# A change to a kernel

A Trainium2 kernel in raw Bass. Each change is traced through the code before it is run; then its result is given, and at the end why.

## The inputs

From the reference program:

~~~python
kernel_name = 'mk_flamingo_gated_d1_seqx_r8_0825c8'
~~~

The reference program's inputs, by name, type and shape:

~~~text
x: float32 [16, 64, 256]
ctx_1024: float32 [16, 64, 128]
g_xattn: float32 [1]
g_ffn: float32 [1]
L0_xattn_Wq: float32 [256, 2048]
L0_xattn_Wk: float32 [128, 2048]
L0_xattn_Wv: float32 [128, 2048]
L0_xattn_Wo: float32 [2048, 256]
L0_xattn_gq: float32 [128]
L0_xattn_gk: float32 [128]
L0_ffn_ln1_w: float32 [256]
L0_ffn_ln2_w: float32 [256]
L0_ffn_wq: float32 [256, 2048]
L0_ffn_wk: float32 [256, 2048]
L0_ffn_wv: float32 [256, 2048]
L0_ffn_wo: float32 [2048, 256]
L0_ffn_gate_w: float32 [16, 256]
L0_ffn_eg_w: float32 [16, 176, 256]
L0_ffn_eu_w: float32 [16, 176, 256]
L0_ffn_ed_w: float32 [16, 256, 176]
L0_ffn_sg_w: float32 [352, 256]
L0_ffn_su_w: float32 [352, 256]
L0_ffn_sd_w: float32 [256, 352]
~~~

## The kernel

This version passes the check below. Parts that the changes do not touch are left out, as marked.

~~~python
from contextlib import ExitStack
import concourse.bass as bass
from concourse import mybir
F32 = mybir.dt.float32
F32R = mybir.dt.float32r
ALU = mybir.AluOpType
ACT = mybir.ActivationFunctionType
AX = mybir.AxisListType.X
P = 128
LN_EXP = "natural_log_exp_and_others"
SEQ = 64
HALVES = 2
class Counter:
    def __init__(self, sem):
        self.sem, self.n = sem, 0
    def mark(self, instruction):
        instruction.then_inc(self.sem, 1)
        self.n += 1
# ... lines 19 to 22 left out
    def __init__(self, plan, kind, half, offset, j=0):
        self.plan, self.kind, self.half, self.offset, self.j = plan, kind, half, offset, j
        self.count = plan.counts[kind]
        self.i = j * 2 + offset
        before = half * self.count + offset
        self.parity = before % 2
        self.pair = j + before // 2
        self.static = isinstance(j, int)
        self.first = self.static and self.i == 0
        self.last = self.static and self.i == self.count - 1
        self.very_first = self.first and half == 0
# ... lines 34 to 43 left out
    def prev(self):
        if not self.first:
            return Unit(self.plan, self.kind, self.half, self.offset - 1, self.j)
        return self.plan.last_of(self.stage_number - 1)
# ... lines 48 to 56 left out
        self.plan, self.kind, self.half, self.i = plan, kind, half, i
        self.count = plan.counts[kind]
        self.n = half * self.count + i + 1
        self.first, self.last = i == 0, i == self.count - 1
        self.very_first = self.first and half == 0
        self.stage_number = plan.stages.index((kind, half))
        self.needs_tokens, self.tokens_number = self.first, self.stage_number + 1
        self.deferred = not (self.last and half == HALVES - 1)
# ... lines 65 to 69 left out
    def prev(self):
        if not self.first:
            return Pair(self.plan, self.kind, self.half, self.i - 1)
        return self.plan.last_of(self.stage_number - 1) if self.stage_number else None
    def of(self, h):
        return 2 * (self.n - 1) + h + 1
class Plan:
    def __init__(self, stages, counts, straight, pieces):
        self.stages, self.counts, self.straight, self.pieces = stages, counts, straight, pieces
    def unit(self, stage_number, i):
        kind, half = self.stages[stage_number]
# ... lines 81 to 85 left out
    def piece(self, u, slot=0):
# ... lines 87 to 102 left out
def plan_of(heads, chunks, shared_chunks):
# ... lines 104 to 113 left out
    beside_pairs("a", 1, ("y", 0), stats=(1, 2), rough=(1, 1), norm=(2, 2), sums=(3, 0), root=(3, 1), scale=(4, 2),
                 turn=(5, 0))
# ... lines 116 to 122 left out
    stages = [(kind, half) for kind in "abm" for half in range(HALVES)]
    return Plan(stages, {"a": pairs, "b": pairs, "m": chunks}, chunks - shared_chunks - 1, pieces)
def flamingo_layer(nc, x, ctx_t, ctx, head_a, head_b, pair_v, chunk_m, small, out, shared_units):
    TOK, D = x.shape
    H = head_a.shape[0]
    C = ctx_t.shape[0]
    CH = chunk_m.shape[0]
    E = 16
# ... lines 131 to 133 left out
    HT = TOK // HALVES
    NT = HT // P
    KD = D // P
    SPB = P // SEQ
# ... lines 138 to 141 left out
    GROUP = 32
    QUADS = P // GROUP
    G = 2 * NT
# ... lines 145 to 149 left out
    PAIR = 2 * P
# ... lines 151 to 153 left out
    SM_ID = SM_GATE + KD * E
# ... lines 155 to 157 left out
    with ExitStack() as stack:
        def sb(name, shape, dt=F32):
            return stack.enter_context(nc.sbuf_tensor(name, shape, dt))
# ... lines 161 to 165 left out
        ident = sm[:, SM_ID:SM_ID + P]
# ... lines 167 to 184 left out
        raw_b2 = [sb(f"raw_b2_{p}", [P, B2]) for p in range(2)]
# ... lines 186 to 191 left out
        wo_hi, wo_lo = halves_of("wo", [P, D])
# ... lines 193 to 195 left out
        sq_q, sq_k = sb("sq_q", [P, 2, HT]), sb("sq_k", [P, 2, HT])
        qt, kt = sb("qt", [P, 2, HT]), sb("kt", [P, 2, HT])
        vs = [sb(f"vs{p}", [P, NT, PAIR]) for p in range(2)]
# ... lines 199 to 205 left out
        attn = sb("attn", [P, G, SEQ])
        rows_t = sb("rows_t", [P, NT, 2, SEQ])
        pv_hi, pv_lo = sb("pv_hi", [P, 2, HT], F32R), sb("pv_lo", [P, 2, HT], F32R)
        half_wide = [a[:].rearrange("p g k -> p (g k)")[:, 0:HT // 2] for a in (ln_k, r_k)]
        gs, gu = ln_k[:].rearrange("p g k -> p (g k)"), r_k[:].rearrange("p g k -> p (g k)")
        hh = raw_a[:, 0:HT]
        unit_w = [sb(f"unit_w{h}", [P, GROUPS, HT]) for h in range(HALVES)]
        bn = sb("bn", [P, NT, 6])
        mv = sb("mv", [P, NT, 2])
# ... lines 215 to 221 stand in the diff
        pair1, pair2 = (a[:].rearrange("p h (a e f) -> p (h a) e f", e=E, f=E) for a in (sq_q, sq_k))
        cw = sb("cw", [P, NT, E, UNITS])
        acc = [psum("acc0"), psum("acc1")]
        bank_q, bank_k, bank_v = psum("bank_q"), psum("bank_k"), psum("bank_v")
        bank_s, bank_t, bank_p = psum("bank_s"), psum("bank_t"), psum("bank_p")
        ld_small, ld_rest, ld_ctx, ld_gates = sem("ld_small"), sem("ld_rest"), sem("ld_ctx"), sem("ld_gates")
        ld_ctxt = [sem(f"ld_ctxt{h}") for h in range(HALVES)]
        ld_x = [[sem(f"ld_x{h}_{t}") for t in range(NT)] for h in range(HALVES)]
# ... lines 230 to 232 left out
        ld_b2 = [sem(f"ld_b2_{p}") for p in range(2)]
# ... lines 234 to 238 left out
            return {n: sem(f"{tag}_{n}") for n in names.split()}
        A = stage_sems("a", "wq_hi wq_lo wk_hi wk_lo q_done k_done sq_q sq_k qt kt scores raw scaled max "
# ... lines 241 to 247 stand in the diff
        pe_gate = sem("pe_gate")
        pe_cw = sem("pe_cw")
        tok_ready, first_tokens = sem("tok_ready"), sem("first_tokens")
        cw_ready = sem("cw_ready")
        var_ready, eps_ready, rough = sem("var_ready"), sem("eps_ready"), sem("rough")
# ... lines 253 to 258 left out
        ctxt_hi_ready, ctxt_lo_ready = sem("ctxt_hi_ready"), sem("ctxt_lo_ready")
        down_part, wo_part = sem("down_part"), sem("wo_part")
# ... lines 261 to 298 stand in the diff
        @block.sync
        def _(sp):
# ... lines 301 to 306 left out
            def load_b2(u, h):
                sp.dma_start(raw_b2[h][:], head_b[2 * u.i + h, :, B1:B1 + B2]).then_inc(ld_b2[h], 16)
            def load_v(u):
                sp.dma_start(raw_v[:], pair_v[u.i]).then_inc(ld_v, 16)
            def load_m1(u):
                sp.dma_start(raw_m1[u.parity][:], chunk_m[bass.ds(u.i, 1), :, 0:M1].rearrange("h p n -> p (h n)")).then_inc(ld_m1[u.parity], 16)
            def load_m2(u):
                sp.dma_start(raw_m2[u.parity][:], chunk_m[bass.ds(u.i, 1), :, M1:M1 + M2].rearrange("h p n -> p (h n)")).then_inc(ld_m2[u.parity], 16)
# ... lines 315 to 389 left out
        def _(pe):
            def project(bank, w_hi, w_lo, m_hi, m_lo, chunks=KD, ks=None):
                ks = ks or range(chunks)
                n = 3 * ks[0]
                for k in ks:
                    cols = slice(k * P, (k + 1) * P)
# ... lines 396 to 403 left out
            def await_acc(u, bank):
                if u.stage_number:
                    if u.kind == "m" and u.half:
                        pe.wait_ge(out_ready, bank + 1)
                    else:
                        pe.wait_ge(acc_free, 2 * u.stage_number - 1 + bank)
# ... lines 410 to 422 left out
            def output(u, h):
                if u.kind == "a":
                    pe.wait_ge(A["pv_lo"], QUADS * u.n)
                    if u.weighs_values:
# ... lines 427 to 437 stand in the diff
                add_output(u, 1, wo_hi[1][:], wo_lo[1][:], slice(NT // 2, NT)).then_inc(B["wo_done"], 1)
            def output_chunk(u):
                pe.wait_ge(M["wd_lo"], u.done())
                for tiles_of, number in u.parts(NT):
                    pe.wait_ge(M["hh_lo"], number)
                    last = add_output(u, u.parity, wo_hi[u.parity][:], wo_lo[u.parity][:], tiles_of)
                last.then_inc(M["down"], 1)
            def project_gate(u):
                if u.needs_tokens:
                    pe.wait_ge(xt_lo_ready, KD * u.tokens_number)
                if not u.in_first_pair:
                    pe.wait_ge(M["silu"], u.done(2))
                pe.wait_ge(M["wg_lo"], u.done())
                project(gate_bank(u), wq_hi[u.parity], wq_lo[u.parity], tokens_hi(u), tokens_lo(u)).then_inc(M["g_done"], 1)
            def project_up(u, ks=range(KD)):
                if not u.in_first_pair:
                    pe.wait_ge(M["hh"], u.done(2))
                pe.wait_ge(M["wu_lo"], u.done())
                last = project(up_bank(u), wk_hi[u.parity], wk_lo[u.parity], tokens_hi(u), tokens_lo(u), ks=ks)
                if ks[-1] == KD - 1:
                    last.then_inc(M["u_done"], 1)
            def project_queries(u, h):
                stage = stages[u.kind]
                if u.needs_tokens and not h:
                    pe.wait_ge(xt_lo_ready, KD * u.tokens_number)
                if u.kind == "b" and h:
                    pe.wait_ge(B["qt"], u.of(0))
                pe.wait_ge(stage["wq_lo"], u.of(h))
                project(query_bank(u, h), wq_hi[h], wq_lo[h], tokens_hi(u), tokens_lo(u)).then_inc(stage["q_done"], 1)
# ... lines 467 to 474 stand in the diff
                    if u.needs_tokens and not h:
                        pe.wait_ge(ctxt_lo_ready, u.half + 1)
                    toks = slice(u.half * HT, (u.half + 1) * HT)
                    last = project(bank, wk_hi[h], wk_lo[h], lambda k: ctxt_hi[:, toks], lambda k: ctxt_lo[:, toks], 1)
                else:
                    last = project(bank, wk_hi[h], wk_lo[h], tokens_hi(u), tokens_lo(u))
                last.then_inc(stage["k_done"], 1)
            def project_values(u, second_tiles):
                pe.wait_ge(B["wv_lo"], u.n)
                if second_tiles:
                    pe.wait_ge(B["vs"], 2 * u.n - 1)
                for b in range(NT // 2):
                    t = b + second_tiles * (NT // 2)
                    n = 0
                    for k in range(KD):
                        x_hi, x_lo = (x[u.half][:, k, t * P:(t + 1) * P] for x in (xt_hi, xt_lo))
                        cols = slice(k * PAIR, (k + 1) * PAIR)
                        for m, w in ((x_hi, wv_hi), (x_hi, wv_lo), (x_lo, wv_hi)):
                            last = nc.tensor.matmul(bank_v[:, b * PAIR:(b + 1) * PAIR], m, w[:, cols],
# ... lines 494 to 496 left out
            def value_out(u):
                pe.wait_ge(A["kt"], u.of(1) + 2)
                for h in range(2):
                    pe.wait_ge(ld_a2[h], 16 * u.n)
                    last = nc.tensor.matmul(bank_k[:, h * D:(h + 1) * D], raw_a2[h][:, AV:AV + C], raw_a2[h][:, AO:AO + D],
                                            start=True, stop=True)
                last.then_inc(A["vo_done"], 1)
# ... lines 504 to 514 stand in the diff
                if not u.very_first:
# ... lines 516 to 522 stand in the diff
                pe.wait_ge(stage["kt"], u.of(1))
                if u.kind == "b":
                    pe.wait_ge(B["qt"], u.of(1))
                if u.kind == "a":
                    pe.wait_ge(A["qt_1"], u.n)
                    for g in range(G):
# ... lines 529 to 554 stand in the diff
                pe.wait_ge(A["attn_t"], u.n)
                turned = rows_t[:].rearrange("p t h q -> p (t h q)").rearrange("p (b n k q) -> p n k b q", n=2, k=2, q=GROUP)
                for n in range(2):
                    for k in range(2):
                        at = ((u.half * 2 + n) * 2 + k) * C
                        for j in range(QUADS):
                            rows = slice(j * GROUP, (j + 1) * GROUP)
                            last = nc.tensor.matmul(context_of(u, j)[:, :, n, :], ctx_sb[rows, at:at + C],
                                                    turned[rows, n, k], start=k == 0, stop=k == 1)
                last.then_inc(A["pv_done"], 1)
# ... lines 565 to 581 stand in the diff
                for k, bank in enumerate(banks):
                    for t in range(NT):
                        last = nc.tensor.transpose(bank[:, t * P:(t + 1) * P], hn[:, t, k * P:(k + 1) * P], ident)
# ... lines 585 to 592 stand in the diff
                if piece == "logits":
                    pe.wait_ge(xt_ready, step[1] + 1)
                    pe.wait_ge(xt_lo_ready, KD * (PREP[step] + 1))
                    for t in range(NT):
                        for k in range(KD):
                            for j in range(0, P, GROUP):
                                last = nc.tensor.matmul(turn_banks(u)[1][j:j + GROUP, t * E:(t + 1) * E],
# ... lines 600 to 614 left out
            def turned_tokens(u):
                piece, step = piece_at(u)
                return [(xt_lo_ready, KD * (PREP[step] + 1))] if piece == "turn" else []
# ... lines 618 to 631 stand in the diff
                scores(u)
                if prev:
# ... lines 634 to 646 left out
                else:
                    pe.wait_ge(A["pv_lo"], QUADS * (prev.n - 1) + 1)
# ... lines 649 to 662 left out
                else:
                    project_queries(nxt, 1)
                    project_values(nxt, False)
                    pe.wait_ge(B["kt"], nxt.of(0))
# ... lines 667 to 669 left out
                    pe.wait_ge(A["pv_lo"], QUADS * u.n)
            def self_pair(u):
# ... lines 672 to 675 left out
                if nxt.kind == "b":
                    project_queries(nxt, 0)
# ... lines 678 to 691 stand in the diff
                    project_keys(nxt, 1)
                    project_values(nxt, True)
# ... lines 694 to 698 left out
            def chunk(u):
                prev, nxt = u.prev(), u.next()
# ... lines 701 to 706 stand in the diff
                elif nxt:
                    project_up(nxt)
                late = piece_at(u)[0] == "turn"
# ... lines 710 to 721 left out
            def project_first_queries(u):
                pe.wait_ge(A["wq_lo"], u.of(0))
                pe.wait_ge(xt_hi_ready, KD)
                for k in range(KD):
                    cols = slice(k * P, (k + 1) * P)
# ... lines 727 to 748 left out
        def _(act_e):
# ... lines 750 to 780 left out
            def prepare(u, slot=0):
                piece, step = piece_at(u, slot)
# ... lines 783 to 811 left out
            def take_k(u, h):
                stage, bank = stages[u.kind], key_bank(u, h)
# ... lines 814 to 818 left out
            def take_v(u, second_tiles):
                act_e.wait_ge(B["v_done"], 2 * u.n - (not second_tiles))
                if u.n > 2:
                    act_e.wait_ge(B["pv_done"], u.n - 2)
                at = second_tiles * (NT // 2)
                nc.scalar.activation(vs[u.n % 2][:, at:at + NT // 2, :], bank_v[:].rearrange("p (t n) -> p t n", n=PAIR),
                                     ACT.Copy).then_inc(B["vs"], 1)
            def log_q(u):
                act_e.wait_ge(A["ssq"], u.n)
                nc.scalar.activation(ln_q[:], ssq[:], ACT.Ln).then_inc(A["ln_q"], 1)
# ... lines 829 to 836 left out
                nc.scalar.activation(half_wide[1], half_wide[0], ACT.Exp, scale=-0.5).then_inc(A["r_k"], 1)
            def exponentials(u):
# ... lines 839 to 857 stand in the diff
                nc.scalar.activation(wk_hi[h][:, 0:P], raw_a1[h][:, AK:AK + P], ACT.Copy).then_inc(A["wk_hi"], 1)
            def take_value_out(u):
                act_e.wait_ge(A["vo_done"], u.n)
                nc.scalar.activation(vo_hi[:, 2 * u.i:2 * u.i + 2, :], bank_k[:].rearrange("p (h n) -> p h n", h=2),
                                     ACT.Copy).then_inc(A["vo_hi"], 1)
            def gate(u):
                act_e.wait_ge(M["g_done"], u.done())
                if not u.very_first:
                    act_e.wait_ge(M["weighted"], u.done(1))
                nc.scalar.activation(gs, gate_bank(u)[:], ACT.Silu).then_inc(M["silu"], 1)
            def split_hidden(u):
                if u.in_first_pair:
                    act_e.wait_ge(B["wo_done"], plan.last_of(u.stage_number - 1).of(u.i))
                else:
                    act_e.wait_ge(M["down"], u.done(2))
                for part, number in u.parts(HT):
                    act_e.wait_ge(M["hh"], number)
                    nc.scalar.activation(pv_hi[:, u.parity, part], hh[:, part], ACT.Copy).then_inc(M["hh_hi"], 1)
# ... lines 876 to 910 left out
            def self_pair(u):
# ... lines 912 to 916 left out
                exponentials(u)
                if nxt.kind == "b":
# ... lines 919 to 934 stand in the diff
                    act_e.wait_ge(B["wo_done"], plan.last_of(u.stage_number - 1).of(u.i))
                else:
                    act_e.wait_ge(M["down"], u.done(2))
                act_e.wait_ge(ld_m2[u.parity], u.loads())
                nc.scalar.activation(wo_hi[u.parity][:], raw_m2[u.parity][:], ACT.Copy).then_inc(M["wd_hi"], 1)
            def split_up(u, used):
                act_e.wait_ge(B["k_done"] if u.in_first_pair else M["u_done"], used)
                act_e.wait_ge(ld_m1[u.parity], u.loads())
                nc.scalar.activation(wk_hi[u.parity][:], raw_m1[u.parity][:, MU:MU + D], ACT.Copy).then_inc(M["wu_hi"], 1)
# ... lines 944 to 995 left out
        def _(v):
# ... lines 997 to 1011 left out
            def prepare_piece(piece, step, u=None, between=None):
# ... lines 1013 to 1067 left out
                if piece == "logits":
                    v.wait_ge(pe_gate, half + 1)
                    logits = turn_banks(u)[1][:, 0:NT * E].rearrange("p (t e) -> p t e", e=E)
# ... lines 1071 to 1089 left out
                if piece == "weights":
                    link(nc.vector.tensor_reduce(rmax[:, 3, :], rt[:, 5], AX, ALU.add))
                    link(nc.vector.reciprocal(rmax[:, 1, :], rmax[:, 3, :]))
                    nc.vector.tensor_tensor(cw[:], rt[:, 5].unsqueeze(3).to_broadcast([P, NT, E, UNITS]),
                                            per_expert(rmax[:, 1, :]).unsqueeze(3).to_broadcast([P, NT, E, UNITS]),
                                            ALU.mult).then_inc(cw_ready, 1)
                if piece == "blend":
                    link(nc.vector.scalar_tensor_tensor(xs[:, half], ys[:, half], tg[:, 1:2], xs[:, half],
                                                        ALU.mult, ALU.add))
# ... lines 1099 to 1118 stand in the diff
                return ap.rearrange("p (a g) k -> p a g k", a=2)
            def mask_rest():
                v.wait_ge(ld_rest, 16)
                rest = by_part(sc[:])[:, 0, :, GROUP:SEQ]
                mask = sm[:, SM_MASK:SM_MASK + GROUP].unsqueeze(1).to_broadcast([P, G // 2, GROUP])
                link(nc.vector.tensor_scalar(rest, mask, 0.0, -1e30, ALU.mult, ALU.add))
            def scale_scores(u):
                stage = stages[u.kind]
                found = groups(bank_s[:])
                if u.kind == "a":
                    v.wait_ge(A["r_k"], u.n)
                v.wait_ge(stage["scores"], u.n)
# ... lines 1131 to 1139 left out
                else:
                    for part in range(2):
                        seen = (part + 1) * GROUP
                        mask = sm[:, SM_MASK + SEQ - seen:SM_MASK + SEQ].unsqueeze(1).to_broadcast([P, G // 2, seen])
                        scaled = nc.vector.scalar_tensor_tensor(by_part(sc[:])[:, part, :, 0:seen],
                                                                by_part(found)[:, part, :, 0:seen], SCALE, mask,
                                                                ALU.mult, ALU.add)
                    scaled.then_inc(B["scaled"], 1)
            def take_max(u):
                stage = stages[u.kind]
                v.wait_ge(stage["scaled"], u.n)
                nc.vector.tensor_reduce(sc_max[:], sc[:], AX, ALU.max).then_inc(stage["max"], 1)
            def subtract_max(u):
                stage = stages[u.kind]
                v.wait_ge(stage["max"], u.n)
                nc.vector.tensor_tensor(sc_sub[:], sc[:], sc_max[:].unsqueeze(2).to_broadcast([P, G, SEQ]),
                                        ALU.subtract).then_inc(stage["sub"], 1)
            def normalise(u):
                stage = stages[u.kind]
                v.wait_ge(stage["exp"], u.n)
                nc.vector.tensor_reduce(ex_sum[:], ex[:], AX, ALU.add).then_inc(stage["sum"], 1)
                v.wait_ge(stage["sum"], u.n)
                nc.vector.reciprocal(ex_inv[:], ex_sum[:]).then_inc(stage["inv"], 1)
                v.wait_ge(stage["inv"], u.n)
# ... lines 1164 to 1174 stand in the diff
                    nc.vector.tensor_tensor(qt[:, 0], query_bank(u, 0)[:], gqk[:].to_broadcast([P, HT]), ALU.mult)\
                        .then_inc(A["qt"], 1)
                else:
                    v.wait_ge(B["q_done"], u.of(h))
                    nc.vector.tensor_copy(qt[:, h], query_bank(u, h)[:]).then_inc(B["qt"], 1)
            def split_queries(u, h, user):
                if user:
                    v.wait_ge(stages[user.kind]["q_done"], user.of(h))
                if u.kind == "a":
                    v.wait_ge(ld_a1[h], 16 * u.n)
                    nc.vector.tensor_copy(wq_hi[h][:], raw_a1[h][:, AQ:AQ + D]).then_inc(A["wq_hi"], 1)
                elif u.kind == "b":
                    v.wait_ge(ld_b1[h], 16 * u.n)
                    nc.vector.tensor_copy(wq_hi[h][:], raw_b1[h][:, 0:D]).then_inc(B["wq_hi"], 1)
                else:
                    v.wait_ge(ld_m1[h], 16)
                    nc.vector.tensor_copy(wq_hi[h][:], raw_m1[h][:, MG:MG + D]).then_inc(M["wg_hi"], 1)
            def split_keys(u, h, user):
                if user and u.kind != "m":
                    v.wait_ge(stages[user.kind]["k_done"], user.of(h))
                if u.kind == "a":
                    nc.vector.tensor_copy(wk_hi[h][:, 0:P], raw_a1[h][:, AK:AK + P]).then_inc(A["wk_hi"], 1)
                elif u.kind == "b":
                    nc.vector.tensor_copy(wk_hi[h][:], raw_b1[h][:, D:2 * D]).then_inc(B["wk_hi"], 1)
            def split_gate(u):
                v.wait_ge(M["g_done"], u.done(2))
                v.wait_ge(ld_m1[u.parity], u.loads())
                nc.vector.tensor_copy(wq_hi[u.parity][:], raw_m1[u.parity][:, MG:MG + D]).then_inc(M["wg_hi"], 1)
            def split_values(u):
                if u.n > 1:
# ... lines 1205 to 1215 stand in the diff
                nc.vector.tensor_tensor(vo_lo[:, two, :], bank_k[:].rearrange("p (h n) -> p h n", h=2), vo_hi[:, two, :],
                                        ALU.subtract).then_inc(A["vo_lo"], 1)
            def weigh_gate(u):
# ... lines 1219 to 1224 left out
                v.wait_ge(M["silu"], u.done())
                nc.vector.tensor_tensor(gu, gs, weights, ALU.mult).then_inc(M["weighted"], 1)
            def multiply_up(u):
                v.wait_ge(M["weighted"], u.done())
                v.wait_ge(M["u_done"], u.done())
                if not u.very_first:
                    v.wait_ge(M["hh_hi"], u.done(1))
# ... lines 1232 to 1238 left out
            def read_acc(last):
                kind, half = last.kind, last.half
                by_bank = kind == "b" and half == HALVES - 1
                for b in range(2):
# ... lines 1243 to 1247 left out
                    part = acc[b][:].rearrange("p (t d) -> p t d", d=D)
# ... lines 1249 to 1255 left out
                    gate = tg[:, 0:1] if kind == "a" else tg[:, 1:2]
# ... lines 1257 to 1298 left out
            def self_pair(u):
                prev, nxt = u.prev(), u.next()
                after = nxt.next()
                if u.very_first:
# ... lines 1303 to 1316 stand in the diff
                if early:
                    prepare_piece(*piece_at(u), u)
# ... lines 1319 to 1326 stand in the diff
                    take_q(nxt, 1)
                if nxt.kind == "m":
                    weigh_gate(nxt)
                if not u.deferred:
# ... lines 1331 to 1385 left out
        def _(pool):
# ... lines 1387 to 1419 left out
            def split_out(u, h):
                pool.wait_ge(B["wo_hi"], u.of(h))
                rest(wo_lo[h][:], raw_b2[h][:], wo_hi[h][:], B["wo_lo"])
# ... lines 1423 to 1466 left out
                run_units(pool, kind, half, bodies[kind])
_INS = ["x", "ctx_t", "ctx", "head_a", "head_b", "pair_v", "chunk_m", "small"]
# ... lines 1469 to 1476 stand in the diff
    def in_heads(w, chunks):
        h = w.shape[1] // P
        return w.reshape(chunks, P, h, P).transpose(2, 1, 0, 3).reshape(h, P, chunks * P)
    def out_heads(w):
        return w.reshape(-1, P, w.shape[1])
    wv_t = a["L0_xattn_Wv"].reshape(C, -1, P).transpose(1, 2, 0)
# ... lines 1483 to 1488 left out
    E, I, _ = a["L0_ffn_eg_w"].shape
# ... lines 1490 to 1494 left out
    gate = in_chunks(a["L0_ffn_eg_w"], a["L0_ffn_sg_w"])
# ... lines 1496 to 1506 left out
        np.eye(P, dtype=f), mask, np.broadcast_to(tie, (P, E * E))], axis=1)
    ctx_pairs = ctx.reshape(HALVES, 2, 4, 2, SEQ // 2, C).transpose(2, 4, 0, 1, 3, 5).reshape(P, -1)
    return {"x": x, "ctx_t": ctx.T, "ctx": ctx_pairs, "head_a": head_a, "head_b": head_b, "pair_v": pair_v, "chunk_m": chunk_m, "small": small}
def kernel(**inputs):
# ... lines 1511 to 1513 left out
    laid = {k: np.ascontiguousarray(v) for k, v in lay_out(inputs, np).items()}
    nc = bacc.Bacc("TRN2", target_bir_lowering=False, num_devices=1)
    aps = [nc.dram_tensor(f"in_{n}", laid[n].shape, mybir.dt.from_np(laid[n].dtype), kind="ExternalInput").ap() for n in _INS]
# ... lines 1517 to 1520 stand in the diff
~~~

## The check

Each version is built for the chip and then run in the instruction-level simulator with its race detector on. The run must end, and the outputs must be finite and agree with the reference within bounds. A version can fail by a data race, a semaphore race, a deadlock, NaN or inf, wrong values, a read of memory that it has not written, or a refusal by the build. The simulator fills memory that was never written with NaN and refuses most reads of bytes that still belong to an earlier tile.

## Change 1, to the kernel above

~~~diff
--- before.py
+++ after.py
@@ -215,7 +215,7 @@
         ms = sb("ms", [P, NT])
         st = sb("st", [P, 8, NT])
         sums_t = sb("sums_t", [P, HT // 2])
-        eps_var, eps_q, ssq = sb("eps_var", [P, HALVES, NT]), sb("eps_q", [P, G // 2]), sb("ssq", [P, G])
+        eps_var, ssq = sb("eps_var", [P, HALVES, NT]), sb("ssq", [P, G])
         junk = sb("junk", [P, D])
         rt = sb("rt", [P, 6, NT, E])
         rmax = sb("rmax", [P, 4, NT])
@@ -241,7 +241,7 @@
                        "sub exp sum inv norm attn_t vo_done vo_hi vo_lo ssk_done ssq_done ssq ln_q qt_1 "
                        "ln_k r_k r_q pv_done pv_hi pv_lo wo_done")
         B = stage_sems("b", "wq_hi wq_lo wk_hi wk_lo wv_hi wv_lo wo_hi wo_lo q_done k_done v_done qt kt vs scores scaled "
-                       "max sub exp sum inv norm t_done attn_t pv_done pv_hi pv_lo wo_done")
+                       "max sub exp sum inv norm attn_t pv_done pv_hi pv_lo wo_done")
         M = stage_sems("m", "wg_hi wg_lo wu_hi wu_lo wd_hi wd_lo g_done u_done silu weighted hh hh_hi hh_lo down")
         dve, act = Counter(sem("dve_step")), Counter(sem("act_step"))
         pe_tr = sem("pe_tr")
@@ -261,38 +261,41 @@
         out_ready = sem("out_ready")
         def groups(ap):
             return ap.rearrange("p (g k) -> p g k", k=SEQ)
-        def quads(ap):
-            return ap.rearrange("p h (n j q) -> p h n j q", j=QUADS, q=SEQ)
-        def by_tile(ap):
-            return ap.rearrange("p (h n q) -> p h n q", h=2, q=SEQ)
+        def keys_of(ap, j):
+            return ap.rearrange("p h (n j k) -> p h n j k", j=QUADS, k=SEQ)[:, :, :, j, :]
+        def tokens_of(ap, j):
+            return ap.rearrange("p h (t j q) -> p h t j q", j=QUADS, q=GROUP)[:, :, :, j, :]
+        def queries_at(n, part, j):
+            at = (n * 2 + part) * P + j * GROUP
+            return slice(at, at + GROUP)
         stages = {"a": A, "b": B, "m": M}
         plan = plan_of(H, CH, SHARED)
         STAGES = plan.stages
         PREP = {(step, half): n for n, (step, half) in enumerate((s_, h_) for s_ in "xyt" for h_ in range(HALVES))}
         piece_at, run_units = plan.piece, plan.run
         def turn_banks(u):
-            return (bank_t, bank_p) if u.kind == "a" else (bank_p, bank_s if u.kind == "b" else bank_t)
+            return (bank_t, bank_p) if u.kind == "a" else (bank_p, bank_t)
         def query_bank(u, h):
             return bank_v if u.kind == "a" and h else bank_q
-        def by_sequence(ap, row):
-            return ap.rearrange("p h (n r q) -> p h n r q", r=SPB, q=SEQ)[:, :, :, row, :]
-        def value_bank(h):
-            return (bank_p, bank_t)[h]
+        def head_bank(u, j):
+            return (bank_k, bank_v if u.deferred else bank_q, bank_p, bank_t)[j]
         def context_bank(u, j):
             return (bank_k, bank_p, bank_t, bank_v if u.deferred else bank_s)[j]
+        def by_token(bank):
+            return bank[:, 0:HT // 2].rearrange("p (h t q) -> p h t q", h=2, q=GROUP)
         def context_of(u, j):
             return context_bank(u, j)[:, 0:HT // 2].rearrange("p (h n q) -> p h n q", h=2, q=SEQ)
         def key_bank(u, h):
             if u.kind == "a":
                 return (bank_k, bank_s)[h] if u.n <= 2 else (bank_s, bank_k)[h]
-            return (bank_s, bank_q)[h] if u.very_first else bank_k
+            return (bank_s, bank_q if u.very_first else bank_k)[h]
         def key_sums(u):
             turned = u.n > 1 and plan.piece(u.prev())[0] == "turn"
             return (bank_v if turned else bank_p)[:, 0:HT // 2]
         def gate_bank(u):
             return (bank_q, bank_v)[u.parity]
         def up_bank(u):
-            return (bank_k, bank_s)[u.parity]
+            return (bank_s, bank_k)[u.parity]
         x_v = x.rearrange("(h t p) d -> h p t d", h=HALVES, p=P)
         out_v = out.rearrange("(h t p) d -> h p t d", h=HALVES, p=P)
         block = stack.enter_context(nc.Block())
@@ -427,11 +430,11 @@
                         pe.wait_ge(A["vo_lo"], u.n)
                     add_output(u, h, vo_hi[:, 2 * u.i + h, :], vo_lo[:, 2 * u.i + h, :]).then_inc(A["wo_done"], 1)
                 else:
-                    pe.wait_ge(B["pv_lo"], u.of(1))
+                    pe.wait_ge(B["pv_lo"], QUADS * u.n)
                     pe.wait_ge(B["wo_lo"], u.of(h))
                     add_output(u, h, wo_hi[h][:], wo_lo[h][:]).then_inc(B["wo_done"], 1)
             def last_outputs(u):
-                pe.wait_ge(B["pv_lo"], u.of(1))
+                pe.wait_ge(B["pv_lo"], QUADS * u.n)
                 pe.wait_ge(B["wo_lo"], u.of(1))
                 add_output(u, 0, wo_hi[0][:], wo_lo[0][:]).then_inc(B["wo_done"], 1)
                 add_output(u, 1, wo_hi[1][:], wo_lo[1][:], slice(0, NT // 2)).then_inc(wo_part, 1)
@@ -467,8 +470,8 @@
             def project_keys(u, h):
                 stage, bank = stages[u.kind], key_bank(u, h)
                 pe.wait_ge(stage["wk_lo"], u.of(h))
-                if h and bank is bank_k and u.kind == "b":
-                    pe.wait_ge(B["kt"], u.of(0))
+                if not h and u.kind == "b" and not u.very_first:
+                    pe.wait_ge(B["scaled"], u.n - 1)
                 if h and bank is bank_q:
                     pe.wait_ge(B["qt"], u.of(1))
                 if u.kind == "a":
@@ -504,11 +507,9 @@
             def norm_q(u):
                 pe.wait_ge(A["sq_q"], u.of(1))
                 pe.wait_ge(A["qt"], u.n)
-                if u.first:
-                    place_variance(u)
                 for j in range(QUADS):
                     last = nc.tensor.matmul(bank_q[j * GROUP:(j + 1) * GROUP, 0:HT // 2], ones_of[:, 0:GROUP],
-                                            quads(sq_q[:])[:, :, :, j, :], start=True, stop=True)
+                                            tokens_of(sq_q[:], j), start=True, stop=True)
                 last.then_inc(A["ssq_done"], 1)
             def norm_k(u):
                 pe.wait_ge(A["sq_k"], u.of(1))
@@ -516,7 +517,7 @@
                     pe.wait_ge(A["qt_1"], u.n)
                 for j in range(QUADS):
                     last = nc.tensor.matmul(key_sums(u)[j * GROUP:(j + 1) * GROUP], ones_of[:, 0:GROUP],
-                                            quads(sq_k[:])[:, :, :, j, :], start=True, stop=True)
+                                            keys_of(sq_k[:], j), start=True, stop=True)
                 last.then_inc(A["ssk_done"], 1)
             def scores(u):
                 stage = stages[u.kind]
@@ -529,26 +530,18 @@
                         h, part, n = g // 4, g // 2 % 2, g % 2
                         for j in range(QUADS):
                             at = (n * QUADS + j) * SEQ
-                            queries = slice(at + part * GROUP, at + (part + 1) * GROUP)
                             last = nc.tensor.matmul(bank_s[j * GROUP:(j + 1) * GROUP, g * SEQ:(g + 1) * SEQ],
-                                                    qt[:, h, queries], kt[:, h, at:at + SEQ], start=True, stop=True)
+                                                    qt[:, h, queries_at(n, part, j)], kt[:, h, at:at + SEQ], start=True, stop=True)
                     last.then_inc(A["scores"], 1)
                     return
                 for g in range(G):
                     part, h, n = g // 4, g // 2 % 2, g % 2
                     seen = (part + 1) * GROUP
                     for j in range(QUADS):
-                        at = (2 * j + n) * SEQ
-                        queries = slice(at + part * GROUP, at + (part + 1) * GROUP)
-                        last = nc.tensor.matmul(bank_s[j * GROUP:(j + 1) * GROUP, g * SEQ:g * SEQ + seen], qt[:, h, queries],
-                                                kt[:, h, at:at + seen], start=True, stop=True)
+                        keys = kt[:, h].rearrange("p (n a j c) -> p n j a c", a=2, j=QUADS, c=GROUP)[:, n, j, 0:part + 1]
+                        last = nc.tensor.matmul(bank_s[j * GROUP:(j + 1) * GROUP, g * SEQ:g * SEQ + seen],
+                                                qt[:, h, queries_at(n, part, j)], keys, start=True, stop=True)
                 last.then_inc(B["scores"], 1)
-            def turn_attn(u):
-                pe.wait_ge(B["norm"], u.n)
-                for b in range(G // 2):
-                    last = nc.tensor.transpose(bank_t[:, b * P:(b + 1) * P],
-                                               attn[:, 2 * b:2 * b + 2, :].rearrange("p t k -> p (t k)"), ident)
-                last.then_inc(B["t_done"], 1)
             def context_values(u):
                 if u.very_first:
                     pe.wait_ge(ld_ctx, 16)
@@ -565,17 +558,24 @@
             def head_values(u):
                 pe.wait_ge(B["vs"], 2 * u.n)
                 pe.wait_ge(B["attn_t"], u.n)
-                turned = rows_t[:].rearrange("p n a q -> p (n a q)").rearrange("p (n a h q) -> p n h a q", a=2, h=2, q=GROUP)
+                if u.deferred:
+                    pe.wait_ge(B["vs"], 2 * u.n + 2)
+                else:
+                    pe.wait_ge(M["silu"], 1)
+                turned = rows_t[:].rearrange("p t h q -> p (t h q)")\
+                    .rearrange("p (a h n k q) -> p h n k a q", a=2, h=2, n=2, q=GROUP)
                 values = vs[u.n % 2]
-                for g in range(G):
-                    h, n = divmod(g, NT)
-                    cols = slice(g * SEQ, (g + 1) * SEQ)
-                    for c in range(P // SEQ):
-                        width = slice(h * P + c * SEQ, h * P + (c + 1) * SEQ)
-                        for r in range(SPB):
-                            rows = slice(r * SEQ, (r + 1) * SEQ)
-                            last = nc.tensor.matmul(value_bank(r)[c * SEQ:(c + 1) * SEQ, cols], values[rows, n, width],
-                                                    turned[rows, n, h], start=True, stop=True)
+                for h in range(2):
+                    for n in range(2):
+                        for k in range(2):
+                            for c in range(P // SEQ):
+                                width = slice(h * P + c * SEQ, h * P + (c + 1) * SEQ)
+                                for j in range(QUADS):
+                                    rows = slice(j * GROUP, (j + 1) * GROUP)
+                                    found = by_token(head_bank(u, j))[c * SEQ:(c + 1) * SEQ, h, 2 * n + k:2 * n + 2]
+                                    last = nc.tensor.matmul(found, values[rows, 2 * n + k, width],
+                                                            turned[rows, h, n, k, k:], start=k == 0, stop=True,
+                                                            skip_group_check=True)
                 last.then_inc(B["pv_done"], 1)
             def turn_tokens(step, banks):
                 pe.wait_ge(tok_ready, PREP[step])
@@ -585,8 +585,6 @@
                     last.then_inc(pe_tr, 1)
             def prepare(u):
                 piece, step = piece_at(u)
-                if piece in ("turn", "logits", "spread") and u.kind == "b":
-                    pe.wait_ge(B["scaled"], u.n)
                 if piece == "turn":
                     turn_tokens(step, turn_banks(u))
                     return [(xt_lo_ready, KD * PREP[step] + k + 1) for k in range(KD)]
@@ -618,14 +616,6 @@
             def release(held):
                 for semaphore, value in held:
                     pe.wait_ge(semaphore, value)
-            def place_variance(u):
-                pe.wait_ge(eps_ready, u.half + 1)
-                variance = eps_var[:, u.half, :].rearrange("p (n t) -> p t n", n=2)
-                for j in range(QUADS):
-                    for part in range(2):
-                        row = j % 2 * SEQ + part * GROUP
-                        nc.tensor.matmul(bank_q[j * GROUP:(j + 1) * GROUP, HT // 2 + part * 2:HT // 2 + part * 2 + 2],
-                                         ident[:, row:row + GROUP], variance[:, j // 2], start=True, stop=True)
             def cross_pair(u):
                 prev, nxt = u.prev(), u.next()
                 norm_q(u)
@@ -678,14 +668,14 @@
                     project_keys(nxt, 0)
                 else:
                     project_gate(nxt)
+                    pe.wait_ge(B["scaled"], u.n)
                     project_up(nxt)
-                    pe.wait_ge(B["pv_lo"], prev.of(1))
+                    pe.wait_ge(B["pv_lo"], QUADS * prev.n)
                     prepare(u)
                 output(prev, 0)
                 if nxt.kind == "b":
                     output(prev, 1)
                     held = prepare(u)
-                turn_attn(u)
                 if nxt.kind == "b":
                     project_queries(nxt, 1)
                     project_values(nxt, False)
@@ -701,6 +691,7 @@
                 if nxt:
                     project_gate(nxt)
                 if u.very_first:
+                    pe.wait_ge(B["pv_lo"], QUADS * (prev.n - 1) + 1)
                     project_up(nxt, range(1))
                     last_outputs(prev)
                     project_up(nxt, range(1, KD))
@@ -839,19 +830,19 @@
                 stage = stages[u.kind]
                 act_e.wait_ge(stage["sub"], u.n)
                 nc.scalar.activation(ex[:], sc_sub[:], ACT.Exp).then_inc(stage["exp"], 1)
-            def take_turned(u):
-                act_e.wait_ge(B["t_done"], u.n)
-                nc.scalar.activation(rows_t[:].rearrange("p n a (h q) -> p (a h) n q", q=GROUP),
-                                     bank_t[:].rearrange("p (b n q) -> p b n q", n=QUADS, q=GROUP), ACT.Copy)\
-                    .then_inc(B["attn_t"], 1)
             def take_context_values(u):
                 act_e.wait_ge(A["pv_done"], u.n)
                 for j in range(QUADS):
-                    nc.scalar.activation(quads(pv_hi[:])[:, :, :, j, :], context_of(u, j), ACT.Copy).then_inc(A["pv_hi"], 1)
+                    nc.scalar.activation(tokens_of(pv_hi[:], j), by_token(context_bank(u, j)), ACT.Copy).then_inc(A["pv_hi"], 1)
             def take_head_values(u):
                 act_e.wait_ge(B["pv_done"], u.n)
-                for r in range(SPB):
-                    nc.scalar.activation(by_sequence(pv_hi[:], r), by_tile(value_bank(r)[:]), ACT.Copy).then_inc(B["pv_hi"], 1)
+                for j in range(QUADS):
+                    nc.scalar.activation(tokens_of(pv_hi[:], j), by_token(head_bank(u, j)), ACT.Copy).then_inc(B["pv_hi"], 1)
+            def round_out(u, h):
+                if u.n > 1:
+                    act_e.wait_ge(B["wo_done"], u.of(h) - 2)
+                act_e.wait_ge(ld_b2[h], 16 * u.n)
+                nc.scalar.activation(wo_hi[h][:], raw_b2[h][:], ACT.Copy).then_inc(B["wo_hi"], 1)
             def round_keys(u, h, user):
                 act_e.wait_ge(A["k_done"], user.of(h))
                 act_e.wait_ge(ld_a1[h], 16 * u.n)
@@ -919,16 +910,18 @@
                     take_k(nxt, 0)
                     if after.kind == "m":
                         split_up(after, nxt.of(0))
+                if nxt.kind == "m":
+                    gate(nxt)
                 prepare(u)
-                take_turned(u)
                 prepare(u, 1)
+                for h in range(2):
+                    round_out(u, h)
                 if nxt.kind == "b":
                     take_v(nxt, False)
                     take_k(nxt, 1)
                     if after.kind == "m":
                         split_up(after.next(), nxt.of(1))
                 if not u.deferred:
-                    gate(nxt)
                     take_head_values(u)
             def split_down(u):
                 if u.in_first_pair:
@@ -1099,20 +1092,19 @@
             def split_context_values(u):
                 for j in range(QUADS):
                     v.wait_ge(A["pv_hi"], QUADS * (u.n - 1) + j + 1)
-                    nc.vector.tensor_tensor(quads(pv_lo[:])[:, :, :, j, :], context_of(u, j), quads(pv_hi[:])[:, :, :, j, :],
+                    nc.vector.tensor_tensor(tokens_of(pv_lo[:], j), by_token(context_bank(u, j)), tokens_of(pv_hi[:], j),
                                             ALU.subtract).then_inc(A["pv_lo"], 1)
             def split_head_values(u):
-                for r in range(SPB):
-                    v.wait_ge(B["pv_hi"], u.of(r))
-                    nc.vector.tensor_tensor(by_sequence(pv_lo[:], r), by_tile(value_bank(r)[:]), by_sequence(pv_hi[:], r),
+                for j in range(QUADS):
+                    v.wait_ge(B["pv_hi"], QUADS * (u.n - 1) + j + 1)
+                    nc.vector.tensor_tensor(tokens_of(pv_lo[:], j), by_token(head_bank(u, j)), tokens_of(pv_hi[:], j),
                                             ALU.subtract).then_inc(B["pv_lo"], 1)
             def add_variance(u):
                 v.wait_ge(A["ssq_done"], u.n)
-                if u.first:
-                    dve.mark(nc.vector.tensor_copy(eps_q[:], bank_q[:, HT // 2:HT // 2 + G // 2]))
+                v.wait_ge(eps_ready, u.half + 1)
                 link(nc.vector.transpose(sums_t[:], bank_q[:, 0:HT // 2]))
                 found = sums_t[:].rearrange("p (h n a q) -> p h a n q", h=2, n=2, q=GROUP)[:, :, :, :, 0]
-                variance = eps_q[:].rearrange("p (a n) -> p a n", a=2).unsqueeze(1).to_broadcast([P, 2, 2, 2])
+                variance = eps_var[:, u.half, :].rearrange("p (n a) -> p a n", a=2).unsqueeze(1).to_broadcast([P, 2, 2, 2])
                 nc.vector.tensor_tensor(ssq[:].rearrange("p (h a n) -> p h a n", h=2, a=2), found, variance, ALU.add)\
                     .then_inc(A["ssq"], 1)
             def by_part(ap):
@@ -1164,11 +1156,14 @@
                 nc.vector.tensor_tensor(attn[:], ex[:], ex_inv[:].unsqueeze(2).to_broadcast([P, G, SEQ]), ALU.mult)\
                     .then_inc(stage["norm"], 1)
             def turn_weights(u):
+                stage = stages[u.kind]
                 if u.n > 1:
-                    v.wait_ge(A["pv_done"], u.n - 1)
-                v.wait_ge(A["norm"], u.n)
+                    v.wait_ge(stage["pv_done"], u.n - 1)
+                elif u.kind == "b":
+                    v.wait_ge(A["pv_done"], u.prev().n)
+                v.wait_ge(stage["norm"], u.n)
                 nc.vector.transpose(rows_t[:].rearrange("p n h q -> p (n h q)"), attn[:].rearrange("p g k -> p (g k)"))\
-                    .then_inc(A["attn_t"], 1)
+                    .then_inc(stage["attn_t"], 1)
             def take_q(u, h):
                 if u.kind == "a":
                     v.wait_ge(A["sq_q"], u.of(0))
@@ -1205,11 +1200,6 @@
                     v.wait_ge(B["v_done"], 2 * (u.n - 1))
                 v.wait_ge(ld_v, 16 * u.n)
                 nc.vector.tensor_copy(wv_hi[:], raw_v[:]).then_inc(B["wv_hi"], 1)
-            def split_out(u, h):
-                if u.n > 1:
-                    v.wait_ge(B["wo_done"], u.of(h) - 2)
-                v.wait_ge(ld_b2[h], 16 * u.n)
-                nc.vector.tensor_copy(wo_hi[h][:], raw_b2[h][:]).then_inc(B["wo_hi"], 1)
             def split_value_out(u):
                 v.wait_ge(A["vo_hi"], u.n)
                 two = slice(2 * u.i, 2 * u.i + 2)
@@ -1303,14 +1293,14 @@
                     mask_rest()
                 scale_scores(u)
                 take_max(u)
-                subtract_max(u)
                 if prev.kind == "b":
                     split_head_values(prev)
+                subtract_max(u)
                 if nxt.kind == "b":
                     split_values(nxt)
+                    take_q(nxt, 0)
                 normalise(u)
-                if nxt.kind == "b":
-                    take_q(nxt, 0)
+                turn_weights(u)
                 if u.first:
                     read_acc(prev)
                 early = piece_at(u)[0] in ("turn", "logits")
@@ -1319,8 +1309,6 @@
                 if nxt.kind == "b":
                     split_queries(after, 0, nxt)
                     split_keys(after, 0, nxt)
-                for h in range(2):
-                    split_out(u, h)
                 if not early:
                     prepare_piece(*piece_at(u), u)
                 if nxt.kind == "b":
@@ -1469,8 +1457,8 @@
 def lay_out(i, np):
     a = {k: np.asarray(v) for k, v in i.items()}
     f = np.float32
-    x = a["x"].reshape(-1, a["x"].shape[-1])
-    D = x.shape[1]
+    D = a["x"].shape[-1]
+    x = a["x"].reshape(-1, 4, 2, SEQ // 2, D).transpose(0, 2, 1, 3, 4).reshape(-1, D)
     ctx = a["ctx_1024"].reshape(x.shape[0], -1)
     C = ctx.shape[1]
     K = D // P
@@ -1517,4 +1505,5 @@
     out = nc.dram_tensor("out", laid["x"].shape, F32, kind="ExternalOutput").ap()
     flamingo_layer(nc, *aps, out, inputs["L0_ffn_sg_w"].shape[0])
     r = run_bass_kernel_spmd(nc, [{f"in_{n}": laid[n] for n in _INS}], core_ids=[0])
-    return r.results[0]["out"].reshape(inputs["x"].shape)
+    found, shape = r.results[0]["out"], inputs["x"].shape
+    return found.reshape(-1, 2, 4, SEQ // 2, shape[-1]).transpose(0, 2, 1, 3, 4).reshape(shape)
~~~

### Trace

1. The hunks, in order.
- `eps_q` and `B["t_done"]` go.
- Helpers become `keys_of`, `tokens_of`, `queries_at`, `head_bank` and `by_token`. `turn_banks` for "b" becomes (bank_p, bank_t), "b" keys use bank_s and bank_k, and `up_bank` is swapped.
- B `pv_lo` waits count QUADS per pair. `project_keys` waits on `scaled` instead of `kt`.
- `place_variance` and `turn_attn` go. The score operands change.
- `head_values` accumulates into four banks. `prepare` loses its `scaled` wait.
- `self_pair` and `chunk` on PE gain waits.
- ACT loses `take_turned`, gains `round_out`, and calls `gate` earlier.
- DVE gets a new variance source, `turn_weights` for B, and a new order.
- The host permutes x and permutes the output back.

2. Token order. Sizes are HT=512, NT=4, G=8, QUADS=4, GROUP=32. The host reshapes x to (block, j, part, q, D) and transposes to (block, part, j, q). Sequence 4n+j, part a, therefore sits at column (2n+a)*128+32j+q. `queries_at` gives `(n * 2 + part) * P + j * GROUP`, which is the same: n=0, part=0, j=0 gives 0, and n=1, part=1, j=3 gives 480. The final reshape (-1,2,4,32,D) with transpose (0,2,1,3,4) is the inverse. Context keys stay unpermuted at `(n * QUADS + j) * SEQ`, as `keys_of` expects. Indices close.

3. Self scores. Keys are `"p (n a j c) -> p n j a c"`, indexed [n, j, 0:part+1]. For part 0 this is 32 keys, and for part 1 two runs of 32 at 128-column distance. The output has 32 or 64 columns. Is a 3-D moving operand against a 2-D output refused? The unchanged `context_of(u, j)[:, :, n, :]` is [.,2,64] against moving [.,4,32], so equal element counts suffice. Row tiles are not split here, since K=128. This closes.

4. The attention transpose. Self g is (part, h, n), each 64 wide. Vector's 32×32 block transpose gives rows_t[32j+key, (a h n k q)], exactly the new rearrange. `turned[rows, h, n, k, k:]` has shape [32, 2-k, 32]. Key half 1 is used only for query part 1, which is causal. `values[rows, 2n+k, width]` holds tokens 32j+c of tile 2n+k, so the values pair with the right keys.

5. Accumulation bits. For h=0, n=0, j=0: k=0 with start writes columns 0–63 on partitions 0–63, then on 64–127. Then k=1 without start writes columns 32–63 on both halves. Does the c=1 start clear c=0's bits? The Trainium skill's PSUM page states that `first_mm` clears the bank only on the quadrants written, so c=0's bits survive. The next (h, n) starts only after k=1, and clears bits, not data. Each row tile j has its own bank, so the collision between row tiles does not arise. The last trip (h=1, n=1) writes columns 192–255, inside 256.

6. Bank ownership for deferred B pairs. `head_values(prev)` takes bank_k, bank_v, bank_p and bank_t.
- bank_v: `pe.wait_ge(B["vs"], 2 * u.n + 2)` means the following pair's second value tiles have been read.
- bank_k held the next pair's second key. `scores` waits `stage["kt"]` to `u.of(1)`, if `scores` comes first; the call site is left out.
- Could ACT wait for `pv_done` before it raises vs 2n+2? The head of ACT's `self_pair` is left out, so this stays unsettled. Of `pv_done`, `take_v` itself waits only for `u.n - 2`, which is no cycle.

7. Reuse of those banks. `output(prev, 0)` waits `B["pv_lo"], QUADS * u.n`. Four increments per pair come from `split_head_values`, so pair 1 needs 4, pair 2 needs 8, and pair 4 would need 16. Every drain has then finished before `project_values(nxt, False)` or `project_keys(nxt, 1)`. For key 0 in bank_s, `B["scaled"], u.n - 1` covers the earlier score read, and `scores(nxt)` waits for both kt. ACT drains bank j+1 while DVE reads bank j: different banks.

8. Last B pair. bank_q replaces bank_v. Gate 0 was written to bank_q, and `M["silu"] >= 1` shows it was read. ACT's `gate(nxt)` now precedes `round_out` and the drains, and PE issues `project_gate(nxt)` earlier, so no cycle forms. Up 0 uses bank_s after `scaled`. Up 1 uses bank_k after `QUADS * (prev.n - 1) + 1`, exactly the j=0 drain. Gate 1 uses bank_v, last read under the previous pair's `pv_lo`, which PE awaited. bank_q's next gate is chunk 2, after `last_outputs` has waited all four.

9. Preparation banks. Turn and logits on "b" now use bank_t too. PE waits `pv_lo` of prev before `prepare(u)` in both branches, through `output(prev, ...)` or the explicit line. Could `head_values(u)` on the last pair overwrite logits in bank_t before DVE reads them? That depends on which piece the plan places there; those plan lines and the release are left out. DVE's logits read goes through the same `turn_banks(u)[1]`, so the bank is consistent. No printed line shows a clash.

10. rows_t and attn. `turn_weights` waits `stage["pv_done"], u.n - 1`, or for the first B pair `A["pv_done"], u.prev().n`, before overwriting rows_t. `norm` orders the read after the write of attn. The next `normalise` rewrites attn after DVE has waited `pv_hi` of the previous pair in `split_head_values`. That chain passes through `pv_done` and `attn_t`.

11. wo_hi moves to ACT. `round_out` waits `B["wo_done"], u.of(h) - 2`: for pair 2 this is 1 and 2, the first pair's outputs. Pool still waits `wo_hi` before writing wo_lo. For the last pair ACT waits for output(prev, 1) before `take_head_values(u)`. That output needs prev's `pv_lo` and `wo_lo` only, and `head_values(u)` needs silu and attn_t, both issued ahead. No cycle closes in either PE order.

12. DVE order. `take_q(nxt, 0)` now precedes `normalise`. It waits on a projection that PE issues after `scores(u)`, with weights from the previous pair, and it needs no exp or attn of u. qt is free because `scaled` was awaited in `take_max`.

13. Variance. `ssq_done` sums come as (h t q), i.e. (h, n, a, q). The transpose puts q on partitions 32j+q. `eps_var[:, u.half, :]` as (n a) has that same token on that partition, and [P,2,2,2] matches `found`. `eps_ready` to half+1 guards the read, the same value PE waited on before. Dropping `dve.mark` lowers the builder's count consistently, since the counter is incremented only where marked.

14. Context drain. Bank columns are h*128+n*64+part*32+q, which equals (h, t, q) with t=2n+part, so `by_token` and `tokens_of` agree at [P,2,4,32]. Operands are fp32 reads of PSUM by ACT and DVE, which is legal.

15. Weighing. The riskiest new access is `head_values` into bank_v or bank_q, closed by the vs 2n+2 and silu waits. The accumulate bits close on the quadrant rule. What remains open is in left-out lines: ACT's order at the head of `self_pair`, and the release of bank_t. The forecast is that the version passes.

Verdict before the run: it passes the check (chance of passing: 80 in 100).

### Result

The version failed with a data race.

~~~text
PsumBankConflict: PSUM bank conflict (core 0): PE WRITE(bank_v) and the earlier Activation READ(bank_v) both use PSUM bank 4, partitions 0-31, and nothing orders them: the earlier instruction is Activation instruction #318 and engine PE is only synchronized with Activation instructions through #317.
Prior Instruction I-6954 : ACT Activation wait:S[b_v_done]>=2 out=[dt.float32@vs1_set+512:[[1024, 128], [1, 512]]] in=[dt.float32@bank_v_set:[[512, 128], [1, 512]], 0, 1, 0] func=ActivationFunctionType.Copy  update:S[b_vs]++1
Current Instruction I-2548 :  PE Matmult wait:S[b_wv_lo]>=2 out=[dt.float32@bank_v_set:[[512, 128], [1, 256]]] in=[dt.float32r@wv_hi_set:[[512, 128], [1, 256]], dt.float32r@xt_hi0_set:[[1024, 128], [1, 128]]] start_tensor_calc=True stop_tensor_calc=False tile_size=(128, 128) tile_position=(0, 0) 
~~~

## Trying a fix

PE's write is the opening `project_values` of self pair 2 (`b_wv_lo` >= 2, start). Activation's read, instruction #318, is `take_v` of pair 1's second tiles (`b_v_done` >= 2, `vs1` + 512), which raises `b_vs` to 2; PE is synchronized only through #317. With `second_tiles` false nothing awaits `B["vs"]`. Removed `turn_attn` awaited `B["norm"]`, hence pair 1's exponential on ACT, likely behind that read. Later pairs inherit `vs` from `head_values(prev)`; pair 2 has no such predecessor. It needs vs >= 2n-2; waiting in the producer covers every caller. Likewise, for the last pair, old `attn_t` came from ACT after `prepare(u)`; `silu` now precedes it. Readers of bank_p or bank_t there are likely, so `head_values` should await `wo_hi` of head 0, raised after both `prepare` calls.

~~~diff
--- before.py
+++ after.py
@@ -485,6 +485,6 @@
             def project_values(u, second_tiles):
                 pe.wait_ge(B["wv_lo"], u.n)
-                if second_tiles:
-                    pe.wait_ge(B["vs"], 2 * u.n - 1)
+                if second_tiles or u.n > 1:
+                    pe.wait_ge(B["vs"], 2 * u.n - 2 + int(second_tiles))
                 for b in range(NT // 2):
                     t = b + second_tiles * (NT // 2)
@@ -563,4 +563,5 @@
                 else:
                     pe.wait_ge(M["silu"], 1)
+                    pe.wait_ge(B["wo_hi"], u.of(0))
                 turned = rows_t[:].rearrange("p t h q -> p (t h q)")\
                     .rearrange("p (a h n k q) -> p h n k a q", a=2, h=2, n=2, q=GROUP)
~~~

Pair 2 now waits for both value reads of pair 1, whose matmuls PE has already issued, so bank_v is free and no cycle forms. The `wo_hi` wait needs `wo_done` only for the previous pair's head 0, whose `output(prev, 0)` comes earlier on PE, and orders ACT's preparation reads. Remaining risk lies in left-out preparation and release lines, where moving logits to bank_t or another lost `norm` wait may expose a second race. Chance of passing: 75 in 100.

The patched version passed the check.

The run confirms that the order of pair 2's value projection behind pair 1's second read was the missing piece; the patched version was not run on a chip. The `vs` wait cures this. The `wo_hi` wait rests on left-out preparation lines, so its need is unproven. It gives up the overlap of the last pair's `head_values` with ACT's first `round_out`.

## Why change 1 failed

The rule is in the Trainium skill's PSUM page: two engines in one bank and quadrant must be ordered, a read against a write included. The removed wait on `norm` had protected `project_values(nxt, False)` only indirectly, likely because ACT's queue put the value reads ahead of `exponentials(u)`; the lines at the head of ACT's `self_pair` that would show it are left out. A chip would be at risk of `PSUM_COLLISION` or of values overwritten before the copy (not run).

The trace in hindsight. Step 7 went wrong: "Every drain has then finished before `project_values(nxt, False)`". It counted the `pv_lo` drains of head outputs and left out the other reader of bank_v, `take_v`.

Step 6 came close: `B["vs"], 2 * u.n + 2` does cover that reader, but only when prev is a B pair. The first trip, u.n = 1 with a cross pair as prev, was not run by hand. Step 1 noted that `turn_attn` goes, yet no later step asked what its wait had also ordered.

Printed code was enough to raise the fault: `project_values` had a `vs` wait only under `if second_tiles`, and the diff deletes the `norm` wait between `prepare(u)` and that call. Step 15 then named the wait for vs 2n+2 as closing the bank_v risk, which holds for `head_values` but not for pair 2's value projection. Its sentence "What remains open is in left-out lines" was wrong, since this gap lies in printed ones, and so was its forecast of a pass.

To carry over. When a change deletes a wait, list the later accesses on that engine that relied on it, also indirectly. For each reused PSUM bank, find what orders the access after the other engines' earlier accesses to it, by a direct wait or by a chain of waits, and include the first trip after a stage change.
